# A change to a kernel

A Trainium2 kernel in raw Bass. Each change is traced through the code before it is run; then its result is given, and at the end why.

## The inputs

From the reference program:

~~~python
kernel_name = 'mk_flamingo_gated_d2_seqx_r8_a7bb2d'
~~~

The reference program's inputs, by name, type and shape:

~~~text
x: float32 [64, 64, 256]
ctx_2048: float32 [64, 64, 256]
g_xattn: float32 [2]
g_ffn: float32 [2]
L0_xattn_q_w: float32 [256, 2048]
L0_xattn_q_b: float32 [2048]
L0_xattn_k_w: float32 [256, 2048]
L0_xattn_k_b: float32 [2048]
L0_xattn_v_w: float32 [256, 2048]
L0_xattn_v_b: float32 [2048]
L0_xattn_ki_w: float32 [256, 2048]
L0_xattn_ki_b: float32 [2048]
L0_xattn_vi_w: float32 [256, 2048]
L0_xattn_vi_b: float32 [2048]
L0_xattn_o_w: float32 [2048, 256]
L0_xattn_o_b: float32 [256]
L0_xattn_nq_s: float32 [2048]
L0_xattn_nkt_s: float32 [2048]
L0_xattn_nki_s: float32 [2048]
L0_ffn_W: float32 [256, 256]
L0_ffn_b: float32 [256]
L0_ffn_lora_A: float32 [8, 16, 256]
L0_ffn_lora_B: float32 [8, 256, 16]
L0_ffn_gate_w: float32 [8, 256]
L0_ffn_gate_b: float32 [8]
L1_ffn_A: float32 [8, 64, 256]
L1_ffn_Bw: float32 [8, 256, 64]
L1_ffn_Wg: float32 [8, 256]
~~~

## The kernel

This version passes the check below. Parts that the changes do not touch are left out, as marked.

~~~python
from contextlib import ExitStack
import concourse.bass as bass
from concourse import mybir
F32 = mybir.dt.float32
F32R = mybir.dt.float32r
I32 = mybir.dt.int32
ALU = mybir.AluOpType
ACT = mybir.ActivationFunctionType
AXX = mybir.AxisListType.X
P = 128
BATCH, SEQ, D = 64, 64, 256
H, HD = 16, 128
INNER = H * HD
PAIRS = H // 2
DC = D // P
NT = 4
GT = NT * P
NG = BATCH * SEQ // GT
E0, R0 = 8, 16
E1, R1 = 8, 64
# ... lines 21 to 23 left out
B_NT = 2 * NT
# ... lines 25 to 30 left out
class Signal:
    def __init__(self, sem, per):
        self.sem, self.per = sem, per
    def count(self, g, i):
        return g * self.per + (i + 1)
    def wait(self, eng, g, i):
        if not isinstance(g, int) or self.count(g, i) > 0:
            eng.wait_ge(self.sem, self.count(g, i))
class Chain:
    def __init__(self, eng, sem):
        self.eng, self.sem, self.base, self.n = eng, sem, 0, 0
# ... lines 42 to 46 left out
    def wait(self):
        self.eng.wait_ge(self.sem, self.base + self.n)
    def link(self, ins):
        self.mark(ins)
        self.wait()
def rsqrt_guess(dve, chain, y, t, v):
    chain.link(dve.tensor_scalar(t.bitcast(I32), v.bitcast(I32), 1, None, ALU.logical_shift_right))
    chain.link(dve.tensor_scalar(y.bitcast(I32), t.bitcast(I32), -1.0, float(RSQRT_SEED), ALU.mult, ALU.add))
def rsqrt_newton(dve, chain, y, t, v, steps):
    for _ in range(steps):
        chain.link(dve.tensor_tensor(t, y, y, ALU.mult))
        chain.link(dve.scalar_tensor_tensor(out=t, in0=t, scalar=-0.5, in1=v, op0=ALU.mult, op1=ALU.mult))
        chain.link(dve.scalar_tensor_tensor(out=y, in0=t, scalar=1.5, in1=y, op0=ALU.add, op1=ALU.mult))
def moments(dve, chain, moment, var_eps, stats):
    for t in range(NT):
        chain.mark(dve.bn_aggr(moment[:, t, :], stats[:, t, :]))
    chain.wait()
    chain.link(dve.tensor_scalar(var_eps, moment[:, :, 1], LN_EPS, None, ALU.add))
def is_body(b, n):
    return isinstance(b, int) and b == n
# ... lines 67 to 70 left out
                       pattern=[[-1, P]], channel_multiplier=1).then_inc(sem, 1)
IDENT_READY = 2
# ... lines 73 to 79 stand in the diff
    for n, (a, b) in enumerate(((0, 0), (0, 1), (1, 0))):
        last = pe.matmul(out, lhs[a], rhs[b], start=start and n == 0, stop=stop and n == 2, **kw)
    return last
def layers(nc, stack, x, ctx, g_xattn, g_ffn, q_w, q_b, ki_w, ki_b, vi_w, vi_b, o_w, o_b, nq_s, nki_s,
           lora_w, b0, lora_a, lora_b, gate_w, gate_b, exp_a, exp_b, wg1, out, v_dram, o_dram, c_dram):
    x_t = x.rearrange("b s d -> (b s) d").rearrange("(g t p) d -> g p t d", g=NG, p=P)
    c_t = ctx.rearrange("b s d -> (b s) d").rearrange("(g t p) d -> g p t d", g=NG, p=P)
    c_pairs = ctx.rearrange("(g q t b) s d -> t q g b s d", g=NG, q=2, t=2)
    out_t = out.rearrange("b s d -> (b s) d").rearrange("(g t p) d -> g p t d", g=NG, p=P)
    def sb(name, shape, dt=F32):
        return stack.enter_context(nc.sbuf_tensor(name, shape, dt))
# ... lines 91 to 105 left out
    qscale = sb("qscale", [P, H])
# ... lines 107 to 110 left out
    w_hi = {n: sb(f"{n}_hi", [P, DC, INNER], F32R) for n in "qk"}
    w_lo = {n: sb(f"{n}_lo", [P, DC, INNER], F32R) for n in "qk"}
# ... lines 113 to 116 left out
    xs = sb("xs", [P, DC, GT])
    cs = sb("cs", [P, DC, GT])
# ... lines 119 to 124 left out
    nt_t = sb("nt_t", [P, NT])
    sums = sb("sums", [P, 2 * NT])
# ... lines 127 to 133 stand in the diff
        raw = [early.enter_context(nc.sbuf_tensor(f"raw{i}", [P, INNER], F32)) for i in range(4)]
    xt_hi, xt_lo = both("xt", [P, DC, GT])
# ... lines 136 to 144 stand in the diff
    ao_hi, ao_lo = both("ao", [P, GT])
    with ExitStack() as early:
# ... lines 147 to 154 left out
    g1t = both("g1t", [P, DC, E1])
# ... lines 156 to 158 left out
    with ExitStack() as early:
# ... lines 160 to 163 left out
        raw_b1 = early.enter_context(nc.sbuf_tensor("raw_b1", [P, 2, E1, R1], F32))
# ... lines 165 to 169 left out
    x2t = both("x2t", [P, DC, GT])
# ... lines 171 to 173 left out
    ct = sb("ctf", [P, DC, GT])
    with ExitStack() as early:
        xa = early.enter_context(nc.sbuf_tensor("xa", [P, NT, C0 + E0], F32))
        xg = early.enter_context(nc.sbuf_tensor("xg", [P, NT, C0], F32))
        xgt = (early.enter_context(nc.sbuf_tensor("xgt_hi", [P, GT], F32R)),
               early.enter_context(nc.sbuf_tensor("xgt_lo", [P, GT], F32R)))
# ... lines 180 to 182 left out
    th = sb("th", [P, B_NT, DC, D])
# ... lines 184 to 196 left out
    gates = sb("gates", [P, NT, E0])
    csum = sb("csum", [P, NT])
# ... lines 199 to 205 stand in the diff
    s_ones = sem("s_ones")
    s_vec = sem("s_vec")
# ... lines 208 to 218 left out
    s_chain = sem("s_chain")
# ... lines 220 to 242 left out
    gr_read = signal("gr_read", 2 * NT)
# ... lines 244 to 250 left out
    qk_full = signal("qk_full", H)
    l_ready = signal("l_ready", H)
    e_ready = signal("e_ready", H)
    p_ready = signal("p_ready", H)
    pt_full = signal("pt_full", H)
    pt_ready = [signal(f"pt_ready{i}", H) for i in range(2)]
    pv_full = signal("pv_full", H)
    ao_hi_ready = signal("ao_hi_ready", H)
    ao_ready = signal("ao_ready", H)
# ... lines 260 to 309 left out
    CHOICE = [*(("xt3", j, "T", xt3_ready) for j in range(2)), ("gt", 0, "T", gt_ready), ("lg", 0, "T", lg1_read)]
# ... lines 311 to 313 left out
    SIDE = [*CHOICE, *EXPERTS, *MIXTURE,
            *(("tr", t, "N", tr_read) for t in range(NT)), ("xg", 0, "S", xgt_ready),
            *(("lora", j, "S", x2_ready) for j in range(2)), *(("gr", n, "N", gr_read) for n in range(2 * NT)),
            *CONTEXT, ("rk", 0, "N", rr_ready), *(("late", u, "W", late_lo) for u in range(7))]
    GROUP = {"N": 1, "S": -1, "T": -2, "W": 0}
    def parts_of(b):
        if 1 < b < NG - 1:
            return "TSN"
        return {-1: "N", 0: "NW", 1: "SN", NG - 1: "TS"}.get(b, "")
    HOME, count = {}, 0
    newest = [None] * 8
    FIRST = [*((("tr", t, "N", tr_read), 6 + t % 2) for t in range(NT)),
             *((("gr", n, "N", gr_read), (6, 7, 0, 1, 4, 5, 6, 7)[n]) for n in range(2 * NT)),
             (("rk", 0, "N", rr_ready), 6)]
    for (name, i, _, read), bank in FIRST:
        HOME[name, i, 0] = banks[bank], newest[bank]
        newest[bank] = read, 0, i
    for b in range(NG):
        for name, i, part, read in SIDE:
            if part in parts_of(b):
                bank = 6 + count % 2
                HOME[name, i, b + GROUP[part]] = banks[bank], newest[bank]
                newest[bank], count = (read, b + GROUP[part], i), count + 1
# ... lines 337 to 343 stand in the diff
           (LAST, [("lora", j, "S", x2_ready) for j in range(2)], (6, 7)), (LAST, [("xg", 0, "S", xgt_ready)], (0,)),
           (LAST, CONTEXT, (1, 0, 6, 7, 2, 3, 4, 5, 1, 0)), (NEXT, [("y", j, "T", y_ready) for j in range(2)], (6, 7)),
# ... lines 346 to 348 left out
    for g, uses, where in END:
        for (name, i, _, read), bank in zip(uses, where):
            HOME[name, i, g] = banks[bank], newest[bank]
            newest[bank] = (read, g, i)
# ... lines 353 to 356 left out
    def chosen(g, t):
        return v_sb[:, t // 2, 2 * (t % 2):2 * (t % 2) + 2, :].rearrange("p a n -> p (a n)") if g >= NEXT else hm[:, t % 2, :]
    def turned_rows(g, t):
        if g >= NEXT:
            return [v["q"][:, 0, t * C1:(t + 1) * C1].rearrange("p (k n) -> p k n", k=CT1) for v in (w_hi, w_lo)]
        return [v[:, t % 2, :, :] for v in hmt]
    def token_major(bank):
        return bank[:, :].rearrange("p (t c n) -> p t c n", t=2, c=DC)
    def feature_major(buf, i):
        return buf[:, :, 2 * i * P:2 * (i + 1) * P].rearrange("p c (t n) -> p t c n", t=2)
    def live(b, h):
        return 0 <= b - (h < 0) < NG
    late_uses = [
        ([(raw_w0[:, o, c * P:(c + 1) * P], P, c * D + o * P) for c in range(DC) for o in range(2)],
         [(c * D, D, [t[:, c, C0 + E0:M0] for t in m0t]) for c in range(DC)]),
        ([(raw_a0[:, c * P:(c + 1) * P], P, c * C0) for c in range(DC)]
# ... lines 373 to 375 left out
         + [(DC * C0 + DC * E0, DC * E1, [t[:, :, :].rearrange("p c e -> p (c e)") for t in g1t])]),
# ... lines 377 to 387 left out
    GRAM_AT = {(9, "d"): 0, (9, "e"): 1, (10, "b"): 2, (10, "d"): 3}
    AFF_AT = {(11, "b"): 0, (11, "d"): 1, (12, "b"): 2, (12, "d"): 3}
# ... lines 390 to 396 stand in the diff
        return [b - 2] if "T" in parts_of(b) and CHOICE_AT.get(name) == (h + H, p) else []
    LATE_AT = {(14, "c"): 0, (14, "d"): 1, (14, "e"): 2, (15, "a"): 3, (15, "b"): 4, (15, "c"): 5, (15, "d"): 6}
# ... lines 399 to 401 left out
        return v.rearrange("p (q t b n) -> p q b t n", q=2, t=2, b=2)
    def keys(t, b):
# ... lines 404 to 412 stand in the diff
        return pt[t * SEQ:(t + 1) * SEQ, :, :, t * SEQ:(t + 1) * SEQ]
    block = stack.enter_context(nc.Block())
    @block.sync
    def _(sp):
        def view(t, g):
            return t[g] if isinstance(g, int) else t[bass.ds(g, 1)].rearrange("g p t d -> p (g t) d")
        def load_inputs(g):
            gr_read.wait(sp, g - 1, 2 * NT - 1)
            sp.dma_start(xin[:, :, :], view(x_t, g)).then_inc(xin_in.sem, 16)
            for t in range(2):
                for q in range(2):
                    part = c_pairs[t, q]
                    part = part[g:g + 1] if isinstance(g, int) else part[bass.ds(g, 1)]
                    sp.dma_start(cin[t * SEQ:(t + 1) * SEQ, 2 * q:2 * q + 2, :],
# ... lines 427 to 440 left out
        def fetch_outputs(b, p):
            sp.wait_ge(o_full.sem, o_full.count(b, 2 * p - 3))
            if is_body(b, 1):
# ... lines 444 to 475 left out
        def load_residual(g):
            x2_ready.wait(sp, g - 1, 1)
# ... lines 478 to 543 left out
        out_sent.wait(sp, LAST, 31)
# ... lines 545 to 590 left out
    def _(act):
        def high_part(i):
# ... lines 593 to 596 left out
            act.activation(w_hi[n][:, c, :], raw[i][:, :], ACT.Copy).then_inc(s_whi, 1)
# ... lines 598 to 611 left out
        def normalise(g):
            act.wait_ge(scales_ready.sem, scales_ready.count(g, 0))
            for t in range(NT):
                last = act.activation(xin[:, t, :], xin[:, t, :], ACT.Identity, scale=rstd[:, t:t + 1],
                                      bias=shift[:, t:t + 1])
            last.then_inc(xn_ready.sem, 1)
        def transposed(g, t):
            act.wait_ge(tr_full.sem, tr_full.count(g, t))
            if t == 0:
                cs_kept.wait(act, g - 1, 15)
# ... lines 622 to 625 left out
        def split_context(g):
            act.wait_ge(tr_read.sem, tr_read.count(g, NT - 1))
            pj_full.wait(act, g - 1, 3 * (H - 1) + 1)
            act.activation(ct_hi[:, :, :], cs[:, :, :], ACT.Copy).then_inc(split_hi.sem, 1)
        def split_tokens(g):
            pj_full.wait(act, g - 1, 3 * (H - 1) + 2)
            act.activation(xt_hi[:, :, :], xs[:, :, :], ACT.Copy).then_inc(split_hi.sem, 1)
        def attn_hi(g, h):
            act.wait_ge(pv_full.sem, pv_full.count(g, h))
            act.activation(attention_parts(g, h)[0][:, :], attention_bank(g, h)[:, :], ACT.Identity,
                           bias=vecs[:, 4 * H + h % H:4 * H + h % H + 1]).then_inc(ao_hi_ready.sem, 1)
# ... lines 637 to 647 stand in the diff
            bank = pj_ps[(3 * h + j) % 2]
            if j == 0:
                act.activation(k_sb[:, h % 2, :], bank[:, :], ACT.Identity,
                               bias=vecs[:, 3 * H + h:3 * H + h + 1]).then_inc(pj_read.sem, 1)
            elif j == 1:
                t = 2 * (h % 2)
# ... lines 654 to 660 stand in the diff
            for t in tiles:
                last = act.activation(xn[:, t, :], src[:, t, :], ACT.Identity, scale=rstd2[:, t:t + 1],
                                      bias=shift2[:, t:t + 1])
# ... lines 664 to 670 left out
        def gate_exp(s):
            act.wait_ge(gap_ready.sem, gap_ready.count(s, 0))
            act.activation(gexp[:, :], best[:, :], ACT.Exp).then_inc(gexp_ready.sem, 1)
# ... lines 674 to 676 left out
        def affinity(s, j):
            act.wait_ge(aff_full.sem, aff_full.count(s, j))
            act.activation(th[:, j, :, :].rearrange("p c d -> p (c d)"), bank_of("aff", j, s)[:, :], ACT.Tanh,
                           scale=0.5 * float(SEQ) ** -0.5).then_inc(th_ready.sem, 1)
        def turned_gates(s):
            act.wait_ge(gt_full.sem, gt_full.count(s, 0))
            act.activation(gt[:, :], bank_of("gt", 0, s)[0:E1, :], ACT.Copy).then_inc(gt_ready.sem, 1)
        def expert_exp(s):
            act.wait_ge(lg1_ready.sem, lg1_ready.count(s, 0))
            act.activation(ex1[:, :, :], lg1[:, :, :], ACT.Exp).then_inc(ex1_ready.sem, 1)
# ... lines 687 to 695 left out
        def choice_share(b, h, p):
            for e in choice_at(b, h, p, "xn3"):
                later_normalise(e, 2, x2, xn3_ready)
            for j in range(2):
                for e in choice_at(b, h, p, ("xt3", j)):
                    turned(e, "xt3", j, xt3_full, x2t[0], xt3_hi_ready)
# ... lines 702 to 705 left out
        def share(b, h, p):
            n, s, e, parts, at = b + 1, b - 1, b - 2, parts_of(b), (h, p)
            choice_share(b, h, p)
            if "T" in parts:
                if at == (3, "c"):
                    expert_high(e, 0)
                if at == (3, "d"):
                    expert_high(e, 1)
                if at == (4, "d"):
                    expert_high(e, 2)
                if at == (4, "e"):
                    expert_high(e, 3)
            if "S" in parts:
                if at == (5, "e"):
                    later_normalise(s, 0, xres, xn1_ready)
                if at == (6, "c"):
                    turned(s, "xt1", 0, xt1_full, x2t[0], xt1_hi_ready)
                if at == (6, "d"):
                    turned(s, "xt1", 1, xt1_full, x2t[0], xt1_hi_ready)
                if at in ROWS_AT:
                    mixture_rows(s, ROWS_AT[at])
                if at == (8, "a"):
                    gate_exp(s)
                if at == (8, "e"):
                    gated_high(s)
                if at == (10, "d"):
                    later_normalise(s, 1, x2, xn2_ready)
                if at in AFF_AT:
                    affinity(s, 2 * AFF_AT[at])
                    affinity(s, 2 * AFF_AT[at] + 1)
            if "N" in parts:
                if at == (6, "e"):
                    normalise(n)
                if at in TURN_AT:
                    transposed(n, TURN_AT[at])
            if "W" in parts:
                if p == "a" and h % 2 == 0 and 2 <= h // 2 + 1 < PAIRS:
                    value_high(h // 2 + 1)
                if p == "c" and h % 2:
                    output_high((h - 1) // 2)
                if at in LATE_AT:
# ... lines 747 to 752 stand in the diff
            if main:
# ... lines 754 to 772 stand in the diff
            for j in range(2):
                turned(LAST, "xt1", j, xt1_full, x2t[0], xt1_hi_ready)
            for t in range(NT):
                mixture_rows(LAST, t)
            for t in range(NT):
                expert_high(NEXT, t)
# ... lines 779 to 784 left out
            for j in range(2):
                turned(LAST, "xt3", j, xt3_full, x2t[0], xt3_hi_ready)
            turned_gates(LAST)
# ... lines 788 to 800 left out
        split_tokens(0)
# ... lines 802 to 811 left out
        for b in range(2, NG - 1):
            for h in range(H):
# ... lines 814 to 826 stand in the diff
        use = [0]
        def prep_bank():
# ... lines 829 to 855 left out
        def take(name, j, g):
            bank, before = HOME[name, j, g]
            if before is not None:
                read, group, i = before
                read.wait(pe, group, i)
            return bank
        def transposes(b, t):
            g, dst = b + 1, take("tr", t, b + 1)
            if t == 0:
                pe.wait_ge(xn_ready.sem, xn_ready.count(g, 0))
                pe.wait_ge(cin_in.sem, cin_in.count(g, 63))
                split_lo.wait(pe, g - 1, 1)
# ... lines 868 to 885 left out
                      start=True, stop=True).then_inc(rk_full.sem, 1)
        def prob_transpose(g, h):
# ... lines 888 to 895 stand in the diff
                                    prob[:, 2 * q:2 * q + 2, :].rearrange("p t l -> p (t l)"), ident[:, :])
            last.then_inc(pt_full.sem, 1)
        def attend(g, h):
# ... lines 899 to 904 left out
                    last = pe.matmul(dst[:, q, i], v_sb[:, (h // 2) % 2, 2 * q + i, (h % 2) * HD:(h % 2 + 1) * HD],
                                     pt[:, q, i, :], start=True, stop=True)
# ... lines 907 to 918 stand in the diff
            if is_body(g, 1 if h < 0 else 0):
                pe.wait_ge(s_olo, p + 1)
            else:
                pe.wait_ge(so_in[p % 2].sem, so_in[p % 2].count(g - 1, 16 * (h // 4) + 15))
            pe.wait_ge(ao_ready.sem, ao_ready.count(g, h))
            hi, lo = attention_parts(g, h)
            for t in range(NT):
                if h == 0 and t % 2 == 0:
                    x1_ready.wait(pe, g - 1, t // 2)
                s = slice(t * P, (t + 1) * P)
                last = three(pe, o_ps[t // 2][:, (t % 2) * D:(t % 2 + 1) * D], (hi[:, s], lo[:, s]),
                             (so[:, p % 2, 0, h % 2, :], so[:, p % 2, 1, h % 2, :]),
                             start=h % H == 0 and t % 2 == 0, stop=h % H == H - 1, skip_group_check=True)
            last.then_inc(o_full.sem, 1)
        def bank_for(g, u):
            pj_read.wait(pe, g, u - 2)
            return pj_ps[u % 2]
        def values(g, h):
            b, p = bank_for(g, 3 * h + 1), h // 2
            if is_body(g, 0):
                pe.wait_ge(s_vlo, p + 1)
            else:
                pe.wait_ge(sv_in[p % 2].sem, sv_in[p % 2].count(g - 1, 16 * (p // 2) + 15))
            for i in range(2):
                u = 2 * (h % 2) + i
                s = slice(u * P, (u + 1) * P)
                for c in range(DC):
                    last = three(pe, b[:, i * 2 * HD:(i + 1) * 2 * HD], (ct_hi[:, c, s], ct_lo[:, c, s]),
                                 (sv[:, p % 2, 0, c, :], sv[:, p % 2, 1, c, :]), start=c == 0, stop=c == DC - 1)
            last.then_inc(pj_full.sem, 1)
        def project(g, h, j):
            b = bank_for(g, 3 * h + j)
            n, hi, lo = ("k", ct_hi, ct_lo) if j == 0 else ("q", xt_hi, xt_lo)
            if h == 0:
                pe.wait_ge(split_lo.sem, split_lo.count(g, j // 2))
            cols = slice(h * HD, (h + 1) * HD)
            for c in range(DC):
                last = three(pe, b[:, :], (w_hi[n][:, c, cols], w_lo[n][:, c, cols]), (hi[:, c, :], lo[:, c, :]),
                             start=c == 0, stop=c == DC - 1)
            last.then_inc(pj_full.sem, 1)
# ... lines 959 to 1016 left out
        def turned_gates(s):
            dst = take("gt", 0, s)
            pe.wait_ge(xt3_ready.sem, xt3_ready.count(s, 1))
            for c in range(DC):
                last = three(pe, dst[0:E1, :], [v[:, c, :] for v in g1t], [v[:, c, :] for v in x2t],
                             start=c == 0, stop=c == DC - 1)
            last.then_inc(gt_full.sem, 1)
        def gate_logits(s):
            dst = take("lg", 0, s)
            pe.wait_ge(gt_ready.sem, gt_ready.count(s, 0))
            for t in range(NT):
                last = pe.transpose(dst[:, t * E1:(t + 1) * E1], gt[:, t * P:(t + 1) * P], ident[0:E1, 0:E1])
            last.then_inc(lg_full.sem, 1)
# ... lines 1030 to 1066 left out
        def share(b, h, p):
# ... lines 1068 to 1114 left out
                    norms(b)
            if "W" in parts and at in LATE_AT:
# ... lines 1117 to 1143 stand in the diff
                pe.matmul(bank[:, :], a1t[0][:, 0, 0:P], a1t[0][:, 0, :], start=True, stop=True)
        def end():
            for t in range(NT):
                expert_rows(NEXT, t)
# ... lines 1148 to 1156 left out
            for t in range(NT):
                expert_turned(NEXT, t)
# ... lines 1159 to 1177 left out
            for j in range(2):
                expert_out(NEXT, j)
            pe.wait_ge(scales[2].sem, scales[2].count(LAST, 0))
            awake(take("xt3", 0, LAST), 3)
            pe.wait_ge(xn_half[2], 1)
            turned(LAST, "xt3", 0, xn, xt3_full)
# ... lines 1184 to 1188 left out
            gate_logits(LAST)
# ... lines 1190 to 1215 left out
        project(0, 0, 0)
# ... lines 1217 to 1219 left out
        for h in range(H):
            if h == ATT_LAG:
# ... lines 1222 to 1225 left out
        for b in range(2, NG - 1):
            for h in range(H):
# ... lines 1228 to 1243 stand in the diff
    def _(dve):
        chain = Chain(dve, s_chain)
# ... lines 1246 to 1250 left out
        def weight_copies(n):
            v = (0, 3)[n] * H
            dve.tensor_copy(wt[:, :, D:D + 1], vecs[:, v:v + H].unsqueeze(2))
# ... lines 1254 to 1257 left out
        def low_part(i):
            n, c = "qk"[i // 2], i % 2
            dve.wait_ge(s_whi, i + 1)
            dve.tensor_tensor(w_lo[n][:, c, :], raw[i][:, :], w_hi[n][:, c, :].bitcast(F32),
# ... lines 1262 to 1270 left out
        def gram_copies(n):
            b = prepared()
            dve.tensor_copy(gram[:, n, 0, 0:P], b[:, 0:P])
            dve.tensor_scalar(gram[:, n, 0, P:D + 1], b[:, P:D + 1], 2.0, None, ALU.mult).then_inc(s_prepev, 1)
            b = prepared()
            dve.tensor_copy(gram[:, n, 1, P:D], b[:, P:D])
            dve.tensor_scalar(gram[:, n, 1, D:D + 1], b[:, D:D + 1], 2.0, None, ALU.mult).then_inc(s_prepev, 1)
# ... lines 1278 to 1281 left out
        def tile_variances():
            chain.wait()
            moments(dve, chain, moment, var_eps[:, :], stats)
            rsqrt_guess(dve, chain, rstd[:, :], nt_t[:, :], var_eps[:, :])
        def tile_scales():
            rsqrt_newton(dve, chain, rstd[:, :], nt_t[:, :], var_eps[:, :], 3)
            dve.scalar_tensor_tensor(out=shift[:, :], in0=moment[:, :, 0], scalar=-1.0, in1=rstd[:, :],
                                     op0=ALU.mult, op1=ALU.mult).then_inc(scales_ready.sem, 1)
        def gram_sums(g, t):
            dve.wait_ge(gr_full.sem, gr_full.count(g, t))
            if t > 0:
                dve.wait_ge(gr_read.sem, gr_read.count(g, 2 * t - 1))
            for n, src in enumerate((xin, cin)):
                b = bank_of("gr", 2 * t + n, g)
                dve.tensor_tensor_reduce(gram_j[:, n, :], b[:, 0:D], src[:, t, :], 1.0, b[:, D:D + 1], ALU.mult,
                                         ALU.add, sums[:, n * NT + t:n * NT + t + 1]).then_inc(gr_read.sem, 1)
        def square_norms(g):
            dve.wait_ge(gr_read.sem, gr_read.count(g, 2 * NT - 1))
            for n in range(2):
                half = slice(n * NT, (n + 1) * NT)
                chain.mark(dve.tensor_scalar(sums_b[:, half], sums[:, half], beta[:, n:n + 1],
                                             1.0 / INNER, ALU.add, ALU.mult))
            chain.wait()
            chain.link(dve.tensor_scalar(sums_b[:, :], sums_b[:, :], RMS_EPS, None, ALU.add))
            rsqrt_guess(dve, chain, rqk[:, :], nqk_t[:, :], sums_b[:, :])
            rsqrt_newton(dve, chain, rqk[:, :], nqk_t[:, :], sums_b[:, :], 1)
        def norm_factors():
            rsqrt_newton(dve, chain, rqk[:, :], nqk_t[:, :], sums_b[:, :], 2)
            for t in range(NT):
                last = dve.tensor_scalar(diag[:, t, :], ident[:, :], rqk[:, NT + t:NT + t + 1], None, ALU.mult)
            last.then_inc(diag_ready.sem, 1)
        def score_factors(g):
            dve.wait_ge(rk_full.sem, rk_full.count(g, 0))
            b = bank_of("rk", 0, g)
            for t in range(NT):
                for i in range(2):
                    rows = slice(i * SEQ, (i + 1) * SEQ)
                    last = dve.tensor_scalar(rr[rows, g % 2, t, :], b[rows, keys(t, i)],
                                             rqk[rows, t:t + 1], -float(HD) ** -0.5, ALU.mult, ALU.mult)
            last.then_inc(rr_ready.sem, 1)
        def split(g, n):
            lo, hi, src = ((ct_lo, ct_hi, cs), (xt_lo, xt_hi, xs))[n]
            dve.wait_ge(split_hi.sem, split_hi.count(g, n))
            dve.tensor_tensor(lo[:, :, :], src[:, :, :], hi[:, :, :].bitcast(F32),
# ... lines 1326 to 1331 stand in the diff
            dve.wait_ge(ao_hi_ready.sem, ao_hi_ready.count(g, h))
            hi, lo = attention_parts(g, h)
            dve.scalar_tensor_tensor(out=lo[:, :], in0=attention_bank(g, h)[:, :], scalar=vecs[:, v:v + 1],
# ... lines 1335 to 1350 stand in the diff
                dve.wait_ge(o_full.sem, o_full.count(g, H - 1))
                dve.wait_ge(xres_ready.sem, xres_ready.count(g, 0))
            rows = xres[:, 2 * i:2 * i + 2, :].rearrange("p t d -> p (t d)")
            dve.scalar_tensor_tensor(out=rows, in0=o_ps[i][:, :], scalar=tg[:, 0:1], in1=rows,
                                     op0=ALU.mult, op1=ALU.add).then_inc(x1_ready.sem, 1)
        def wide(v):
            return v.unsqueeze(2).to_broadcast([P, NT, E0])
# ... lines 1358 to 1360 left out
        def later_variances():
            chain.wait()
            moments(dve, chain, moment2, var_eps2[:, :], stats2)
            rsqrt_guess(dve, chain, rstd2[:, :], ntmp2[:, :], var_eps2[:, :])
        def later_scales(s, n):
            rsqrt_newton(dve, chain, rstd2[:, :], ntmp2[:, :], var_eps2[:, :], 3)
            dve.scalar_tensor_tensor(out=shift2[:, :], in0=moment2[:, :, 0], scalar=-1.0, in1=rstd2[:, :],
                                     op0=ALU.mult, op1=ALU.mult).then_inc(scales[n].sem, 1)
# ... lines 1369 to 1372 left out
        def mixture_base(s, t):
# ... lines 1374 to 1376 left out
            dve.scalar_tensor_tensor(out=xres[:, t, :], in0=bank_of("xa", t, s)[:, C0 + E0:M0], scalar=tg[:, 2:3],
                                     in1=xres[:, t, :], op0=ALU.mult, op1=ALU.add).then_inc(base_ready.sem, 1)
        def mixture_logits(s):
            dve.wait_ge(xa_ready.sem, xa_ready.count(s, NT - 1))
            chain.link(dve.tensor_tensor(lg0[:, :, :], xa[:, :, C0:C0 + E0],
                                         gbias[:, :].unsqueeze(1).to_broadcast([P, NT, E0]), ALU.add))
        def first_of_largest(values, top, pick):
            chain.link(dve.tensor_reduce(top, values, AXX, ALU.max))
            chain.link(dve.tensor_tensor(work[:, :, :], values, wide(top), ALU.is_ge))
            chain.link(dve.tensor_tensor(work[:, :, :], work[:, :, :], prefer[:, :, :], ALU.mult))
            chain.link(dve.tensor_reduce(best[:, :], work[:, :, :], AXX, ALU.max))
            chain.link(dve.tensor_tensor(pick, work[:, :, :], wide(best[:, :]), ALU.is_equal))
# ... lines 1389 to 1395 left out
        def mixture_weights(s):
# ... lines 1397 to 1402 left out
            chain.wait()
            chain.link(dve.tensor_tensor(gates[:, :, :], pick[0][:, :, :], pick[1][:, :, :], ALU.add))
            dve.tensor_tensor(xg[:, :, :].rearrange("p t (e r) -> p t e r", r=R0),
                              xa[:, :, 0:C0].rearrange("p t (e r) -> p t e r", r=R0),
                              gates[:, :, :].unsqueeze(3).to_broadcast([P, NT, E0, R0]),
                              ALU.mult).then_inc(xg_ready.sem, 1)
# ... lines 1409 to 1412 left out
        def residual(s, name, j, full, gate, src, ready):
            dve.wait_ge(full.sem, full.count(s, j))
            new, old = [v[:, 2 * j:2 * j + 2, :].rearrange("p t d -> p (t d)") for v in (tokens(s), src)]
            dve.scalar_tensor_tensor(out=new, in0=bank_of(name, j, s)[:, :], scalar=gate, in1=old,
                                     op0=ALU.mult, op1=ALU.add).then_inc(ready.sem, 1)
        def context_sum(s):
            dve.wait_ge(cin2_in.sem, cin2_in.count(s, 15))
            chain.link(dve.tensor_reduce(csum[:, :], cin2[:, :, :], AXX, ALU.add))
            dve.tensor_scalar(csum[:, :], csum[:, :], tgh[:, 0:1], None, ALU.mult).then_inc(csum_ready.sem, 1)
# ... lines 1422 to 1435 left out
        def chosen_expert(s, t):
            dve.wait_ge(h_full.sem, h_full.count(s, t))
            dve.tensor_tensor(chosen(s, t).rearrange("p (e r) -> p e r", e=E1),
                              bank_of("h", t, s)[:, :].rearrange("p (e r) -> p e r", e=E1),
                              coef[:, t, :].unsqueeze(2).to_broadcast([P, E1, R1]), ALU.mult).then_inc(hm_ready.sem, 1)
# ... lines 1441 to 1465 left out
        def share(b, h, p):
# ... lines 1467 to 1489 left out
            if "S" in parts:
# ... lines 1491 to 1514 left out
                if at == (9, "b"):
                    dve.wait_ge(base_ready.sem, base_ready.count(s, NT - 1))
                    out_sent.wait(dve, s - 1, 15)
# ... lines 1518 to 1553 left out
            if "W" in parts:
                if p == "a" and h % 2 == 0 and 2 <= h // 2 + 1 < PAIRS:
                    value_low(h // 2 + 1)
                if p == "c" and h % 2:
                    output_low((h - 1) // 2)
# ... lines 1559 to 1581 stand in the diff
            later_stats(src)
            later_variances()
            later_scales(s, n)
            normalise_half(n, src)
        def end():
# ... lines 1587 to 1591 left out
            for t in range(3):
                chosen_expert(NEXT, t)
            for j in range(2):
                turned_low(LAST, "xt1", j, xt1_hi_ready, xt1_ready)
            chosen_expert(NEXT, 3)
# ... lines 1597 to 1605 left out
            for t in range(NT):
                expert_low(NEXT, t)
# ... lines 1608 to 1612 left out
            for j in range(2):
                residual(NEXT, "y", j, y_full, tg[:, 3:4], x2, y_ready)
            for j in range(2):
                turned_low(LAST, "xt3", j, xt3_hi_ready, xt3_ready)
# ... lines 1617 to 1631 left out
        chain.mark(dve.tensor_tensor(bsq[:, 0, :], vecs[:, 0:H], vecs[:, 0:H], ALU.mult))
        chain.mark(dve.tensor_tensor(bsq[:, 1, :], vecs[:, 3 * H:4 * H], vecs[:, 3 * H:4 * H], ALU.mult))
        assert chain.n == BSQ_READY
        chain.link(dve.tensor_tensor(qscale[:, :], vecs[:, H:2 * H], vecs[:, 2 * H:3 * H], ALU.mult))
        chain.mark(dve.tensor_tensor(qbias[:, :], vecs[:, 0:H], qscale[:, :], ALU.mult))
        dve.tensor_reduce(beta[:, :], prepared()[:, 0:2 * H].rearrange("p (n h) -> p n h", n=2), AXX,
# ... lines 1638 to 1646 left out
        split(0, 0)
        split(0, 1)
# ... lines 1649 to 1659 left out
        dve.tensor_scalar(obias[:, :], obias[:, :], tg[:, 0:1], None, ALU.mult).then_inc(s_obias, 1)
        chain.mark(dve.tensor_scalar(bias0[:, :], bias0[:, :], tg[:, 2:3], None, ALU.mult))
        chain.link(dve.tensor_scalar(tgh[:, :], tg[:, 1:2], 0.5, None, ALU.mult))
        for h in range(H):
            if h == ATT_LAG:
                dve.wait_ge(s_ptzero, 1)
            step(0, h)
# ... lines 1667 to 1683 stand in the diff
        "L0_ffn_W", "L0_ffn_b", "L0_ffn_lora_A", "L0_ffn_lora_B", "L0_ffn_gate_w", "L0_ffn_gate_b",
        "L1_ffn_A", "L1_ffn_Bw", "L1_ffn_Wg"]
def build(nc, a, out):
    v_dram = nc.dram_tensor("v_scratch", (PAIRS, P, 2 * DC * 2 * HD), F32, kind="Internal").ap()
    o_dram = nc.dram_tensor("o_scratch", (PAIRS, P, 2 * 2 * D), F32, kind="Internal").ap()
    c_dram = nc.dram_tensor("c_scratch", (NG, P, DC * GT), F32, kind="Internal").ap()
# ... lines 1690 to 1695 left out
def kernel(**inputs):
# ... lines 1697 to 1706 left out
    out = nc.dram_tensor("out_dram", (BATCH, SEQ, D), F32, kind="ExternalOutput").ap()
    build(nc, args, out)
    return _run(nc, [arrays], core_ids=[0]).results[0]["out_dram"]
~~~

## The check

Each version is built for the chip and then run in the instruction-level simulator with its race detector on. The run must end, and the outputs must be finite and agree with the reference within bounds. A version can fail by a data race, a semaphore race, a deadlock, NaN or inf, wrong values, a read of memory that it has not written, or a refusal by the build. The simulator fills memory that was never written with NaN and refuses most reads of bytes that still belong to an earlier tile.

## Change 1, to the kernel above

~~~diff
--- before.py
+++ after.py
@@ -73,7 +73,7 @@
 BSQ_READY = 2
 PREP_USES = 2 + 2 * 10
 PREP_BANKS = 6
-TURN_LAG, ATT_LAG, OUT_LAG = 2, 3, 4
+TURN_LAG, ATT_LAG, OUT_LAG = 2, 3, 3
 POINTS = "abcde"
 DVE_LOWS, POOL_LOWS = (0, 3), (1, 2)
 def three(pe, out, lhs, rhs, start, stop, **kw):
@@ -127,7 +127,7 @@
     sums_b = sb("sums_b", [P, 2 * NT])
     rqk = sb("rqk", [P, 2 * NT])
     nqk_t = sb("nqk_t", [P, 2 * NT])
-    least = sb("least", [P, NT])
+    least = sb("least", [P, 2, NT])
     rsum = sb("rsum", [P, NT])
     rinv = sb("rinv", [P, NT])
     with ExitStack() as early:
@@ -136,9 +136,8 @@
     ct_hi, ct_lo = both("ct", [P, DC, GT])
     v_sb = sb("v_sb", [P, 2, NT, 2 * HD])
     k_sb = sb("k_sb", [P, 2, GT])
-    q_sb = sb("q_sb", [P, GT])
-    logit = sb("logit", [P, NT, SEQ])
-    expo = sb("expo", [P, NT, SEQ])
+    q_sb = sb("q_sb", [P, 2, GT])
+    logit = sb("logit", [P, 2, NT, SEQ])
     prob = sb("prob", [P, NT, SEQ])
     rr = sb("rr", [P, 2, NT, SEQ])
     pt = sb("pt", [P, 2, 2, P])
@@ -199,7 +198,7 @@
     lg1 = sb("lg1", [P, NT, E1])
     ex1 = sb("ex1", [P, NT, E1])
     coef = sb("coef", [P, NT, E1])
-    gt = sb("gt", [E1, GT])
+    gt = th[0:E1, 0, :, :].rearrange("p c d -> p (c d)")
     banks = [stack.enter_context(nc.psum_tensor(f"bank{i}", [P, 512], F32)) for i in range(8)]
     o_ps, pj_ps, at_ps, pv_ps, side = banks[0:2], banks[2:4], banks[4], banks[5], banks[6:8]
     s_ident = sem("s_ident")
@@ -337,7 +336,7 @@
     LAST, NEXT = NG - 1, NG - 2
     newest[0], newest[1] = (x1_ready, LAST, 0), (x1_ready, LAST, 1)
     newest[2], newest[3] = (ao_ready, LAST, H - 2), (pj_read, LAST, 3 * H - 1)
-    newest[4], newest[5] = (l_ready, LAST, H - 1), (ao_ready, LAST, H - 1)
+    newest[4], newest[5] = (ao_ready, LAST, H - 1), (ao_ready, LAST, H - 3)
     END = [(NEXT, CHOICE, (6, 7, 6, 7)), (NEXT, [("h", t, "T", hm_ready) for t in range(NT)], (2, 3, 4, 5)),
            (LAST, MIXTURE[0:2], (6, 7)), (LAST, [("xa", t, "S", xa_ready) for t in range(NT)], (0, 1, 0, 1)),
            (NEXT, [("hm", t, "T", hmt_ready) for t in range(NT)], (2, 3, 4, 5)),
@@ -390,7 +389,7 @@
     ATT_AT = {(13, "b"): 0, (13, "d"): 1}
     CHOICE_AT = {"xn3": (14, "d"), ("xt3", 0): (H, "b"), ("xt3", 1): (H, "d"), "gt": (H + 1, "b"),
                  "lg": (H + 1, "d"), "choice": (H + 1, "e"), "ex1": (H + 2, "a"), "scale": (H + 2, "a")}
-    LAST_CHOICE_AT = {"xn3": (14, "d"), ("xt3", 0): (15, "b"), ("xt3", 1): (15, "c"), "gt": (15, "e")}
+    LAST_CHOICE_AT = {"xn3": (14, "d"), ("xt3", 0): (15, "b"), ("xt3", 1): (15, "c")}
     def choice_at(b, h, p, name):
         if "S" in parts_of(b) and (LAST_CHOICE_AT if b == LAST else CHOICE_AT).get(name) == (h, p):
             return [b - 1]
@@ -404,9 +403,10 @@
         at = (t // 2 * 4 + b * 2 + t % 2) * SEQ
         return slice(at, at + SEQ)
     def attention_bank(g, h):
-        return pj_ps[0] if (g, h) == (LAST, H - 2) else pv_ps
+        return {(LAST, H - 2): pj_ps[0], (LAST, H - 1): at_ps}.get((g, h), pv_ps)
     def attention_parts(g, h):
-        return [v["k"][:, 0, 0:GT] for v in (w_hi, w_lo)] if (g, h) == (LAST, H - 2) else [ao_hi, ao_lo]
+        own = g == LAST and h >= H - 2
+        return [v["k"][:, h - (H - 2), 0:GT] for v in (w_hi, w_lo)] if own else [ao_hi, ao_lo]
     def turned_probs(g, h, t):
         return attention_bank(g, h)[t * SEQ:(t + 1) * SEQ, 0:2 * P].rearrange("p (q b n) -> p q b n", q=2, b=2)
     def pt_part(t):
@@ -637,11 +637,13 @@
         def exps(g, h):
             act.wait_ge(l_ready.sem, l_ready.count(g, h))
             for t in range(NT):
-                last = act.activation(expo[:, t, :], logit[:, t, :], ACT.Exp, scale=-1.0, bias=least[:, t:t + 1],
+                last = act.activation(logit[:, h % 2, t, :], logit[:, h % 2, t, :], ACT.Exp, scale=-1.0, bias=least[:, h % 2, t:t + 1],
                                       accum_out=rsum[:, t:t + 1])
             last.then_inc(e_ready.sem, 1)
         def prob_copy(g, h):
             act.wait_ge(pt_full.sem, pt_full.count(g, h))
+            if g == LAST and h >= H - 2:
+                act.wait_ge(pv_full.sem, pv_full.count(g, h - 1))
             act.activation(pt_part(0), turned_probs(g, h, 0), ACT.Copy).then_inc(pt_ready[0].sem, 1)
         def project(g, h, j):
             act.wait_ge(pj_full.sem, pj_full.count(g, 3 * h + j))
@@ -654,7 +656,7 @@
                 act.activation(v_sb[:, (h // 2) % 2, t:t + 2, :],
                                bank[:, :].rearrange("p (t n) -> p t n", t=2), ACT.Copy).then_inc(pj_read.sem, 1)
             else:
-                act.activation(q_sb[:, :], bank[:, :], ACT.Identity, scale=qscale[:, h:h + 1],
+                act.activation(q_sb[:, h % 2, :], bank[:, :], ACT.Identity, scale=qscale[:, h:h + 1],
                                bias=qbias[:, h:h + 1]).then_inc(pj_read.sem, 1)
         def later_normalise(s, n, src, ready, tiles=range(NT)):
             act.wait_ge(scales[n].sem, scales[n].count(s, 0))
@@ -747,6 +749,7 @@
                     late_high(LATE_AT[at])
         def step(b, h):
             main = live(b, h)
+            final = main and h == H - 1 and not is_body(b, NG - 1)
             share(b, h, "a")
             if live(b, h - ATT_LAG):
                 attn_hi(b, h - ATT_LAG)
@@ -754,19 +757,22 @@
                 project(b, h, 0)
             share(b, h, "b")
             if live(b, h - TURN_LAG):
-                prob_copy(b, h - TURN_LAG)
-            share(b, h, "c")
-            if live(b, h - 1):
-                exps(b, h - 1)
+                exps(b, h - TURN_LAG)
             if main:
                 project(b, h, 1)
-                if h == H - 1 and not is_body(b, NG - 1):
+                if final:
                     split_context(b + 1)
+            share(b, h, "c")
+            soon = main and (h % 2 == 1 or (b, h) == (LAST, H - 2))
+            if soon:
+                project(b, h, 2)
+            if live(b, h - TURN_LAG):
+                prob_copy(b, h - TURN_LAG)
+            if main and not soon:
+                project(b, h, 2)
+            if final:
+                split_tokens(b + 1)
             share(b, h, "d")
-            if main:
-                project(b, h, 2)
-                if h == H - 1 and not is_body(b, NG - 1):
-                    split_tokens(b + 1)
             share(b, h, "e")
         def end():
             later_normalise(LAST, 0, xres, xn1_ready, (2, 3))
@@ -814,13 +820,15 @@
                 step(b, h)
         for h in range(H):
             step(LAST, h)
+        exps(LAST, H - 2)
         exps(LAST, H - 1)
+        prob_copy(LAST, H - 2)
         attn_hi(LAST, H - 3)
-        prob_copy(LAST, H - 2)
+        prob_copy(LAST, H - 1)
+        attn_hi(LAST, H - 2)
+        turned_gates(NEXT)
+        attn_hi(LAST, H - 1)
         expert_exp(NEXT)
-        attn_hi(LAST, H - 2)
-        prob_copy(LAST, H - 1)
-        attn_hi(LAST, H - 1)
         end()
     @block.tensor
     def _(pe):
@@ -888,8 +896,10 @@
             pe.wait_ge(p_ready.sem, p_ready.count(g, h))
             if (g, h) == (LAST, H - 2):
                 pj_read.wait(pe, g, 3 * H - 2)
+            elif (g, h) == (LAST, H - 1):
+                l_ready.wait(pe, g, h)
             else:
-                ao_ready.wait(pe, g, h - 2 if (g, h) == (LAST, H - 1) else h - 1)
+                ao_ready.wait(pe, g, h - 1)
             bank = attention_bank(g, h)
             for q in range(2):
                 last = pe.transpose(bank[:, q * P:(q + 1) * P],
@@ -907,12 +917,12 @@
             last.then_inc(pv_full.sem, 1)
         def scores(g, h):
             pe.wait_ge(pj_read.sem, pj_read.count(g, 3 * h + 2))
-            l_ready.wait(pe, g, h - 1)
+            l_ready.wait(pe, g, h - 1 if (g, h) == (LAST, H - 1) else h - 1 - h % 2)
             for t in range(NT):
                 for i in range(2):
                     s = slice(t * P + i * SEQ, t * P + (i + 1) * SEQ)
-                    last = pe.matmul(at_ps[i * SEQ:(i + 1) * SEQ, t * SEQ:(t + 1) * SEQ],
-                                     q_sb[:, s], k_sb[:, h % 2, keys(t, i)], start=True, stop=True)
+                    last = pe.matmul(at_ps[i * SEQ:(i + 1) * SEQ, (h % 2 * NT + t) * SEQ:(h % 2 * NT + t + 1) * SEQ],
+                                     q_sb[:, h % 2, s], k_sb[:, h % 2, keys(t, i)], start=True, stop=True)
             last.then_inc(qk_full.sem, 1)
         def output(g, h):
             p = (h % H) // 2
@@ -1117,27 +1127,33 @@
                 late_turned(LATE_AT[at])
         def step(b, h):
             main = live(b, h)
-            if live(b, h - OUT_LAG):
-                output(b, h - OUT_LAG)
+            if (b, h) == (0, 2):
+                gr_read.wait(pe, 0, 2 * NT - 1)
+            if h % 2 == 0 and live(b, h - 2):
+                scores(b, h - 2)
+                scores(b, h - 1)
+            if (b, h) == (LAST, H - 1):
+                scores(b, h - 1)
             if live(b, h - ATT_LAG):
                 attend(b, h - ATT_LAG)
             share(b, h, "a")
             if main and (b, h) != (0, 0):
                 project(b, h, 0)
             share(b, h, "b")
+            if main:
+                values(b, h)
+            share(b, h, "c")
             if (b, h) == (0, 1):
                 norms(-1)
-                gr_read.wait(pe, 0, 2 * NT - 1)
-            if live(b, h - 1):
-                scores(b, h - 1)
+            if main:
+                project(b, h, 2)
             if live(b, h - TURN_LAG):
                 prob_transpose(b, h - TURN_LAG)
-            share(b, h, "c")
-            if main:
-                values(b, h)
             share(b, h, "d")
-            if main:
-                project(b, h, 2)
+            if live(b, h - OUT_LAG):
+                output(b, h - OUT_LAG)
+            if (b, h) == (LAST, H - 1):
+                scores(b, h)
             share(b, h, "e")
         def awake(bank, n):
             for _ in range(n):
@@ -1228,16 +1244,15 @@
                 step(b, h)
         for h in range(H):
             step(LAST, h)
-        scores(LAST, H - 1)
-        gate_logits(NEXT)
-        output(LAST, H - 4)
+        turned_gates(NEXT)
+        prob_transpose(LAST, H - 2)
         attend(LAST, H - 3)
-        prob_transpose(LAST, H - 2)
+        prob_transpose(LAST, H - 1)
         attend(LAST, H - 2)
-        prob_transpose(LAST, H - 1)
         output(LAST, H - 3)
         attend(LAST, H - 1)
         output(LAST, H - 2)
+        gate_logits(NEXT)
         output(LAST, H - 1)
         end()
     @block.vector
@@ -1326,6 +1341,8 @@
                               ALU.subtract).then_inc(split_lo.sem, 1)
         def prob_copy(g, h):
             dve.wait_ge(pt_full.sem, pt_full.count(g, h))
+            if g == LAST and h >= H - 2:
+                dve.wait_ge(pv_full.sem, pv_full.count(g, h - 1))
             dve.tensor_copy(pt_part(1), turned_probs(g, h, 1)).then_inc(pt_ready[1].sem, 1)
         def attn_lo(g, h):
             v = 4 * H + h % H
@@ -1335,16 +1352,19 @@
                                      in1=hi[:, :].bitcast(F32), op0=ALU.add,
                                      op1=ALU.subtract).then_inc(ao_ready.sem, 1)
         def logits(g, h):
-            dve.wait_ge(qk_full.sem, qk_full.count(g, h))
+            dve.wait_ge(qk_full.sem, qk_full.count(g, h if (g, h) == (LAST, H - 2) else h + 1 - h % 2))
             if h == 0:
                 dve.wait_ge(rr_ready.sem, rr_ready.count(g, 0))
-            chain.link(dve.tensor_tensor(logit[:, :, :], at_ps[:, 0:NT * SEQ].rearrange("p (t l) -> p t l", t=NT),
-                                         rr[:, (g - (h < 0)) % 2, :, :], ALU.mult))
-            dve.tensor_reduce(least[:, :], logit[:, :, :], AXX, ALU.min).then_inc(l_ready.sem, 1)
+            u = h % 2
+            chain.link(dve.tensor_tensor(logit[:, u, :, :], at_ps[:, u * NT * SEQ:(u + 1) * NT * SEQ].rearrange(
+                "p (t l) -> p t l", t=NT), rr[:, (g - (h < 0)) % 2, :, :], ALU.mult))
+            dve.tensor_reduce(least[:, u, :], logit[:, u, :, :], AXX, ALU.min).then_inc(l_ready.sem, 1)
         def probabilities(g, h):
             dve.wait_ge(e_ready.sem, e_ready.count(g, h))
+            if (g, h) == (LAST, H - 1):
+                dve.wait_ge(pt_full.sem, pt_full.count(g, h - 1))
             chain.link(dve.reciprocal(rinv[:, :], rsum[:, :]))
-            dve.tensor_tensor(prob[:, :, :], expo[:, :, :], rinv[:, :].unsqueeze(2).to_broadcast([P, NT, SEQ]),
+            dve.tensor_tensor(prob[:, :, :], logit[:, h % 2, :, :], rinv[:, :].unsqueeze(2).to_broadcast([P, NT, SEQ]),
                               ALU.mult).then_inc(p_ready.sem, 1)
         def first_residual(g, i):
             if i == 0:
@@ -1559,23 +1579,27 @@
                 if at in LATE_AT:
                     late_low(LATE_AT[at])
         def step(b, h):
-            if h == 0 and not is_body(b, 0) and live(b, 0):
+            first = h == 0 and not is_body(b, 0) and live(b, 0)
+            if first:
                 split(b, 0)
-            if live(b, h - TURN_LAG):
-                probabilities(b, h - TURN_LAG)
-            if h == 0 and not is_body(b, 0) and live(b, 0):
-                split(b, 1)
+            if h % 2 == 0 and live(b, h - 2):
+                logits(b, h - 2)
+                logits(b, h - 1)
+            if (b, h) == (LAST, H - 1):
+                logits(b, h - 1)
             share(b, h, "a")
             if live(b, h - ATT_LAG):
                 attn_lo(b, h - ATT_LAG)
-            if is_body(b, 0) and h == 1:
+            if first:
+                split(b, 1)
+            if (b, h) == (0, 1):
                 score_factors(0)
-            if live(b, h - 1):
-                logits(b, h - 1)
+            share(b, h, "b")
+            if live(b, h - TURN_LAG):
+                probabilities(b, h - TURN_LAG)
+            share(b, h, "c")
             if live(b, h - TURN_LAG):
                 prob_copy(b, h - TURN_LAG)
-            share(b, h, "b")
-            share(b, h, "c")
             share(b, h, "d")
             share(b, h, "e")
         def scales_at_once(s, n, src):
@@ -1667,17 +1691,17 @@
         for b in range(1, NG):
             for h in range(H):
                 step(b, h)
+        logits(LAST, H - 1)
         probabilities(LAST, H - 2)
-        logits(LAST, H - 1)
+        probabilities(LAST, H - 1)
+        prob_copy(LAST, H - 2)
+        attn_lo(LAST, H - 3)
+        prob_copy(LAST, H - 1)
+        attn_lo(LAST, H - 2)
+        attn_lo(LAST, H - 1)
         expert_logits(NEXT)
         expert_choice(NEXT)
-        prob_copy(LAST, H - 2)
-        attn_lo(LAST, H - 3)
-        probabilities(LAST, H - 1)
-        attn_lo(LAST, H - 2)
-        prob_copy(LAST, H - 1)
         expert_scale(NEXT)
-        attn_lo(LAST, H - 1)
         end()
 _INS = ["x", "ctx_2048", "g_xattn", "g_ffn", "L0_xattn_q_w", "L0_xattn_q_b", "L0_xattn_ki_w", "L0_xattn_ki_b",
         "L0_xattn_vi_w", "L0_xattn_vi_b", "L0_xattn_o_w", "L0_xattn_o_b", "L0_xattn_nq_s", "L0_xattn_nki_s",
~~~

### Trace

**Step 1. The hunks in order.**
- `OUT_LAG` 4 becomes 3.
- `least` becomes [P, 2, NT]. `rsum` and `rinv` stay [P, NT], one copy each.
- `q_sb` and `logit` get two slots; `expo` is gone.
- `gt` becomes a view of `th[0:E1, 0]`.
- `newest[4]` and `newest[5]` change; `LAST_CHOICE_AT` loses "gt".
- `attention_bank` and `attention_parts` give the last two heads of LAST `pj_ps[0]`/`at_ps` and `w["k"]` halves 0/1.
- ACT: `exps` works in place on `logit[:, h % 2]`. `prob_copy` gains a `pv_full` wait for the last two heads. `project` writes the `q_sb` slot. `step` is reordered, with `exps` at lag 2. The tail is reordered.
- PE: `prob_transpose`, `scores`, `step` and the tail change; scores come in pairs at even steps.
- DVE: `prob_copy`, `logits`, `probabilities`, `step` and the tail change.

**Step 2. Can `q_sb` and `k_sb` be overwritten under `scores`?** ACT `project(4, j=0)` writes `k_sb[:, 0]` after `pj_full` 3·4. PE issues that projection in step 4 after `scores(2)` and `scores(3)`. Step 5 writes slot 1, last read by `scores(3)`, also in step 4. TensorE matmuls complete in program order, as the Trainium skill's TensorE page states, so `pj_full` covers the earlier reads. `q_sb` follows the same pattern. In LAST, `scores(14)` runs in step 15 before `project(15, 2)`, and that writes slot 1, last read by `scores(13)` in step 14.

**Step 3. Bank 4 in the paired scheme.** `scores(2)` waits `l_ready` for head 2-1-0 = 1; `scores(3)` waits for head 3-1-1 = 1. `logits(2)` waits `qk_full` for head 3, so DVE does not read the bank while PE fills its second half. Columns are 0..255 and 256..511, one 2 KiB bank. In LAST, `scores(14)` waits head 13, `logits(14)` waits `qk_full` 14, and `scores(15)` waits `l_ready` 14. The `prob_transpose(15)` into `at_ps` waits `l_ready` 15. No collision appears between these users.

**Step 4. First trips.** `scores(0,0)` and `scores(0,1)` come at step (0,2), after `gr_read.wait(pe, 0, 2 * NT - 1)`, which frees banks 4 and 5 from the "gr" uses. `score_factors(0)` runs on DVE at (0,1), and `norms(-1)` on PE at (0,1). `logits(0,0)` then finds `rr_ready`. `exps(0)` comes at ACT step 2, after `project(2, 0)`, which PE issues without needing `exps`. There is no cycle.

**Step 5. A middle trip for deadlock, steps 6 and 7.** PE step 6: scores 4 and 5 (need `pj_read` 3·5+2, which ACT makes in step 5 before `prob_copy(3)`), attend 3, project k6, values, project q6, transpose 4, output 3. ACT: attn_hi 3, k6, exps 4, v6, prob_copy 4, q6. PE's q6 waits only the read of k6, and transpose 4 waits `p_ready` 4, from DVE after `logits` and `attn_lo(3)`. Step 7: ACT takes q7 before `prob_copy(5)`, and PE issues q7 before transpose 5. Everything is supplied.

**Step 6. `ao` with lag 3.** `attend(4)` at step 7 follows `output(3)` of step 6 on PE, so `pv_full` 4 orders `attn_hi(4)` after the reads of `ao_hi`/`ao_lo`. At the end, heads 14 and 15 use `w["k"]` columns 0..511, read by heads 0 to 3's projections long before. `output(13)` reads `ao` with no later writer there. Other uses of `w["k"]` are in lines left out.

**Step 7. `logit` and `least` in steady state.** `logits(4)` at DVE step 6 rewrites slot 0. Its former reader is `probabilities(2)` at step 4, and DVE's `prob_copy(2)` waited `pt_full` 2, which PE raises after `p_ready` 2. ACT's `exps(2)` was covered by `e_ready`. Slot 1: `logits(5)` at step 6 follows `probabilities(3)` and `prob_copy(3)` of step 5.

**Step 8. `rsum`, the buffer left single.** `exps(h)` writes it through `accum_out=rsum[:, t:t + 1]`; `probabilities(h)` reads it in `dve.reciprocal(rinv[:, :], rsum[:, :])`. What holds `exps(5)` (ACT step 7) behind the reciprocal of head 4 (DVE step 6)? Not `l_ready` 5: `logits(5)` precedes `probabilities(4)` in DVE step 6. ACT itself runs `prob_copy(4)` in step 6, which waits `pt_full` 4, raised after `p_ready` 4, and that follows the reciprocal. So in the body the ordering rests on `prob_copy` standing between two `exps`.

**Step 9. The same buffer in the tail.** ACT: `exps(LAST, H - 2)`, `exps(LAST, H - 1)`, `prob_copy(LAST, H - 2)`. There is no `prob_copy` between the two. DVE: `logits(LAST, H - 1)`, `probabilities(LAST, H - 2)`, `probabilities(LAST, H - 1)`. `exps(15)` has one wait, `l_ready` 15, raised by `logits(15)`, which stands before the reciprocal of head 14. That reciprocal waits `e_ready` 14, raised by the last activation of `exps(14)`, the one immediately ahead of `exps(15)` on ACT. So once `l_ready` 15 is up, ACT may write `rsum[:, 0:1]` for head 15 while DVE is reading `rsum` for head 14. Does PE supply an edge? `scores(15)` is issued in step (LAST, 15), before the tail's `prob_transpose(14)`, and needs only `pj_read` and `l_ready` 14. Nothing in it depends on `p_ready` 14. The old tail had `probabilities(H - 2)` before `logits(H - 1)` on DVE, which supplied this edge. The engines synchronise only by semaphores, so the pair is unordered.

**Step 10. Rest of the tail.** `prob` for head 15 waits `pt_full` 14. `pt` for heads 14 and 15 waits `pv_full` 13 and 14. PE order transpose 14, attend 13, transpose 15, attend 14 matches ACT and DVE, with no cycle. `turned_gates(NEXT)` on PE precedes `gate_logits(NEXT)`, and ACT writes `gt` after `attn_hi(14)`, whose `pv_full` PE has already raised. `gt` over `th[0]`: `gt_full` follows PE's earlier work and the next `affinity` waits `aff_full`, after PE's `gate_logits`; this closes if PE alone reads `th`, and those lines are left out.

**Step 11. Weighing.** No deadlock or illegal operand was found. The `rsum` write by `exps(LAST, 15)` against the reciprocal of head 14 lacks any ordering on every schedule. The race detector is expected to report it; wrong softmax sums for head 14 would be a secondary effect. The forecast is a data race.

Verdict before the run: it fails with a data race (chance of passing: 5 in 100).

### Result

The version failed with a data race.

~~~text
RaceCondition: Single-core race (core 0)
WRITE(rsum) without proper synchronization with prior op READ(rsum) which is DVE instruction #2165, but this WRITE is only synchronized with DVE instructions through #2164.
Prior Instruction I-18030 : DVE Reciprocal wait:S[e_ready]>=127 out=[dt.float32@rinv_set:[[4, 128], [1, 4]]] in=[dt.float32@rsum_set:[[4, 128], [1, 4]]]  update:S[s_chain]++1
Current Instruction I-3235 : ACT Activation wait:S[l_ready]>=128 out=[dt.float32@logit_set+256:[[512, 128], [1, 64]], dt.float32@rsum_set:[[4, 128], [1, 1]]] in=[dt.float32@logit_set+256:[[512, 128], [1, 64]], dt.float32@least_set+4:[[8, 128], [1, 1]], -1, 0] func=ActivationFunctionType.Exp 
~~~

## Trying a fix

Step 9 found this: the unsynchronised rsum WRITE is `exps(LAST, H - 1)`, waiting only for l_ready 128; the prior READ is head 14's Reciprocal, DVE #2165, waiting for e_ready 127. Repair needs l_ready 128 behind it, so `probabilities(LAST, H - 2)` goes first, without a second buffer.

~~~diff
--- before.py
+++ after.py
@@ -1692,6 +1692,6 @@
             for h in range(H):
                 step(b, h)
+        probabilities(LAST, H - 2)
         logits(LAST, H - 1)
-        probabilities(LAST, H - 2)
         probabilities(LAST, H - 1)
         prob_copy(LAST, H - 2)
~~~

DVE waits for the reciprocal through `chain.link` before `logits(LAST, H - 1)` raises l_ready 128, so `exps(LAST, H - 1)` follows the read. No cycle appears: e_ready 127 needs only l_ready 127, and `scores(LAST, H - 1)` needs nothing from the swapped call. No space is added. The remaining risk is a second fault in the rest of the rearranged tail, for example in the `gt` view of `th` or the left-out uses of `w["k"]`; it looks small. Chance of passing: 87 in 100.

The patched version passed the check.

The pass confirms that the swap removes the reported race and that no other fault shows in the check; the patched version was not run on a chip. It cures the fault and gives up one overlap: head 15's `logits` can no longer run before head 14's reciprocal. "e_ready 127 needs only l_ready 127" leaves out program order: `exps(LAST, H - 2)` also follows ACT's step 15, which closes no cycle. The try's "Repair needs l_ready 128 behind it" is too strong: a wait on `p_ready` of head 14 before `exps(LAST, H - 1)`, or two slots for `rsum`, would also remove the unordered pair.

## Why change 1 failed

The deciding rule, from the Trainium skill's overview, is that engines synchronise only through semaphores and unsynced access is a real hazard. The starting kernel has one `rsum` too. Its DVE tail put `probabilities(LAST, H - 2)` before `logits(LAST, H - 1)`, so the increment of `l_ready` implied the read. A chip could compute head 14's reciprocals from head 15's sums in the failing version, though timing may hide it; not run.

The trace in hindsight. The forecast of a data race was right. Step 9 decided it, and the message confirms the pair and both heads. Step 8 holds as well: it located the body's protection in `prob_copy`, which waits on `pt_full` and so on `p_ready`. Step 10 rested on left-out lines for the readers of `th`, and step 6 for other uses of `w["k"]`. The patched version keeps both arrangements, so the simulator found no fault in them; the chip is not settled. The wrong softmax sums of step 11 were not shown by the run.

To carry over. When a tail is reordered so that two producers run back to back, check each buffer left with one copy: some wait ahead of the second producer, its own or an earlier one on its engine, must rest, directly or through other engines, on an increment that is ordered after the first consumer's read.
